# Earlier first-group normalise and transpose in the set-up phase, with tidying of the vector engine's phase-2 body

A Trainium2 kernel in raw Bass, reviewed for correctness before it was run.

## The reference

~~~python
import numpy as np
import jax
import jax.numpy as jnp
def _softmax(x, axis=-1):
    return jax.nn.softmax(x, axis=axis)
def _gelu(x):
    return jax.nn.gelu(x, approximate=True)
def _silu(x):
    return jax.nn.silu(x)
def _sigmoid(x):
    return jax.nn.sigmoid(x)
def _layernorm(x, axis=-1, eps=1e-05):
    m = jnp.mean(x, axis=axis, keepdims=True)
    v = jnp.var(x, axis=axis, keepdims=True)
    return (x - m) / jnp.sqrt(v + eps)
def _scatter_add(tgt, idx, src, axis=0):
    return tgt.at[idx].add(src)
def _segment_sum(src, seg, n):
    return jax.ops.segment_sum(src, seg, n)
kernel_name = 'mk_recurrent_d1_jaxref_r4_b219f5'
def setup_inputs(seed: int=0):
    np.random.seed(seed)
    _w = jnp.asarray
    def _L0_attn_setup():
        import jax, jax.numpy as jnp
        import numpy as np
        BASE_THETA = 0.5
        K_DOP = 0.2
        K_NOR = 0.15
        K_SERO = 0.1
        DIM = 256
        key = jax.random.key(seed)
        ks = jax.random.split(key, 9)
        scale = 1.0 / np.sqrt(DIM)
        x = jax.random.normal(ks[0], (2, 512, DIM), dtype=jnp.float32)
        Wq = jax.random.normal(ks[1], (DIM, DIM), dtype=jnp.float32) * scale
        bq = jnp.zeros((DIM,), dtype=jnp.float32)
        Wk = jax.random.normal(ks[2], (DIM, DIM), dtype=jnp.float32) * scale
        bk = jnp.zeros((DIM,), dtype=jnp.float32)
        Wv = jax.random.normal(ks[3], (DIM, DIM), dtype=jnp.float32) * scale
        bv = jnp.zeros((DIM,), dtype=jnp.float32)
        Wo = jax.random.normal(ks[4], (DIM, DIM), dtype=jnp.float32) * scale
        bo = jnp.zeros((DIM,), dtype=jnp.float32)
        return {'x': x, 'Wq': Wq, 'bq': bq, 'Wk': Wk, 'bk': bk, 'Wv': Wv, 'bv': bv, 'Wo': Wo, 'bo': bo}
    _L0_attn_in = _L0_attn_setup()
    def _L0_ffn_setup():
        import jax, jax.numpy as jnp
        import numpy as np
        TOP_K = 2
        key = jax.random.key(seed)
        k1, k2, k3 = jax.random.split(key, 3)
        B, S, H, E = (4, 512, 256, 8)
        x = jax.random.normal(k1, (B, S, H), dtype=jnp.float32)
        gate_w = jax.random.normal(k2, (E, H), dtype=jnp.float32) / np.sqrt(H)
        gate_b = jnp.zeros((E,), dtype=jnp.float32)
        expert_w = jax.random.normal(k3, (E, H, H), dtype=jnp.float32) / np.sqrt(H)
        expert_b = jnp.zeros((E, H), dtype=jnp.float32)
        return {'x': x, 'gate_w': gate_w, 'gate_b': gate_b, 'expert_w': expert_w, 'expert_b': expert_b}
    _L0_ffn_in = _L0_ffn_setup()
    _d = {'L0_attn_x': _L0_attn_in['x'], 'L0_attn_Wq': _L0_attn_in['Wq'], 'L0_attn_bq': _L0_attn_in['bq'], 'L0_attn_Wk': _L0_attn_in['Wk'], 'L0_attn_bk': _L0_attn_in['bk'], 'L0_attn_Wv': _L0_attn_in['Wv'], 'L0_attn_bv': _L0_attn_in['bv'], 'L0_attn_Wo': _L0_attn_in['Wo'], 'L0_attn_bo': _L0_attn_in['bo'], 'L0_ffn_gate_w': _L0_ffn_in['gate_w'], 'L0_ffn_gate_b': _L0_ffn_in['gate_b'], 'L0_ffn_expert_w': _L0_ffn_in['expert_w'], 'L0_ffn_expert_b': _L0_ffn_in['expert_b']}
    _x0 = _d['L0_attn_x']
    _d['L0_attn_x'] = jax.random.normal(jax.random.fold_in(jax.random.key(seed), 1), (1, 4096, 256), dtype=_x0.dtype)
    del _x0
    return _d
def reference(L0_attn_x, L0_attn_Wq, L0_attn_bq, L0_attn_Wk, L0_attn_bk, L0_attn_Wv, L0_attn_bv, L0_attn_Wo, L0_attn_bo, L0_ffn_gate_w, L0_ffn_gate_b, L0_ffn_expert_w, L0_ffn_expert_b):
    def _L0_attn_ref(x, Wq, bq, Wk, bk, Wv, bv, Wo, bo):
        import jax, jax.numpy as jnp
        import numpy as np
        BASE_THETA = 0.5
        K_DOP = 0.2
        K_NOR = 0.15
        K_SERO = 0.1
        DIM = 256
        q = jnp.einsum('bsd,ed->bse', x, Wq) + bq
        k = jnp.einsum('bsd,ed->bse', x, Wk) + bk
        v = jnp.einsum('bsd,ed->bse', x, Wv) + bv
        qk = jnp.einsum('bsd,btd->bst', q, k)
        theta = BASE_THETA + K_DOP * jax.nn.sigmoid(qk) + K_NOR * jnp.tanh(qk) + K_SERO * jax.nn.relu(qk)
        attn = jax.nn.softmax(theta, axis=-1)
        out = jnp.einsum('bst,btd->bsd', attn, v)
        return jnp.einsum('bsd,ed->bse', out, Wo) + bo
    def _L0_ffn_ref(x, gate_w, gate_b, expert_w, expert_b):
        import jax, jax.numpy as jnp
        import numpy as np
        TOP_K = 2
        gates = jax.nn.softmax(jnp.einsum('bsh,eh->bse', x, gate_w) + gate_b, axis=-1)
        top_gates, top_idx = jax.lax.top_k(gates, TOP_K)
        expert_out = jnp.einsum('bsh,eoh->bseo', x, expert_w) + expert_b
        selected = jnp.take_along_axis(expert_out, top_idx[..., None], axis=2)
        return (selected * top_gates[..., None]).sum(axis=2)
    x = L0_attn_x
    xn = _layernorm(x, axis=-1)
    s = _L0_attn_ref(xn, L0_attn_Wq, L0_attn_bq, L0_attn_Wk, L0_attn_bk, L0_attn_Wv, L0_attn_bv, L0_attn_Wo, L0_attn_bo)
    g = _silu(_L0_ffn_ref(xn, L0_ffn_gate_w, L0_ffn_gate_b, L0_ffn_expert_w, L0_ffn_expert_b))
    x = x + s * g
    return x
_drawn_inputs = setup_inputs
def setup_inputs(seed=0):
    import zlib
    import numpy as np
    out = dict(_drawn_inputs(seed))
    spreads = {'L0_attn_bq': (0.0, 0.8),
     'L0_attn_bk': (0.0, 0.8),
     'L0_attn_bv': (0.0, 0.342),
     'L0_attn_bo': (0.0, 0.342),
     'L0_ffn_gate_b': (0.0, 0.8),
     'L0_ffn_expert_b': (0.0, 0.8)}
    factors = {}
    for name, (base, spread) in spreads.items():
        noise = np.random.default_rng([zlib.crc32(name.encode()), seed]).standard_normal(out[name].shape)
        drawn = base * np.exp(spread * noise) if base else spread * noise
        out[name] = jnp.asarray(drawn.astype(out[name].dtype))
    for name, factor in factors.items():
        out[name] = (out[name] * factor).astype(out[name].dtype)
    return out
~~~

## The kernel before

This version passed the check below.

Parts that the change does not touch are left out, as marked.

~~~python
from contextlib import ExitStack
import concourse.bass as bass
from concourse import mybir
F32 = mybir.dt.float32
F32R = mybir.dt.float32r
I32 = mybir.dt.int32
U32 = mybir.dt.uint32
ALU = mybir.AluOpType
ACT = mybir.ActivationFunctionType
AX = mybir.AxisListType
P = 128
S = 4096
D = 256
KD = D // P
E = 8
NT = S // P
GT = 2
NG = NT // GT
GW = GT * P
BANK = 512
ROW_STEP = 32
ROWS = 3 * ROW_STEP
NE = E * D // BANK
GC = E + 2
CH = 1024
CPT = S // CH
CPB = 2 * CPT
NB = NT // 2
HPC = CH // BANK
EXP_LAG = 5
T_LAG = 6
EPS = 1e-5
RSQRT_MAGIC = float(0x5F3759DF)
def after(engine, semaphore, count):
    if not isinstance(count, int) or count > 0:
        engine.wait_ge(semaphore, count)
def after_both(engine, semaphore, count, done, done_count):
    if not isinstance(count, int):
        count = engine.to_reg(count)
    engine.wait_ge(done, done_count)
    engine.wait_ge(semaphore, count)
def there(index, end):
    return not isinstance(index, int) or 0 <= index < end
class Steps:
    def __init__(self, engine, semaphore):
        self.engine, self.semaphore, self.base, self.n = engine, semaphore, 0, 0
    def count(self, instruction):
        self.n += 1
        instruction.then_inc(self.semaphore, 1)
    def wait(self, behind=0):
        self.engine.wait_ge(self.semaphore, self.base + (self.n - behind))
    def wait_for(self, instruction):
        self.count(instruction)
        self.wait()
def passes(hi, lo, moving_hi, moving_lo):
    return ((hi, moving_hi), (hi, moving_lo), (lo, moving_hi))
def build(nc, x, wq, wk, wv, wo_t, cols, gate_t, gate_b, expert_t, expert_b, bo, out):
    g_dram = nc.dram_tensor("silu_gate_scratch", [S, D], F32).ap()
    x2, out2 = x[0], out[0]
    ctx = ExitStack()
    with ctx:
        def sb(name, shape, dt=F32, where=ctx, side="left"):
            return where.enter_context(nc.sbuf_tensor(name, shape, dt, side=side))
        def ps(name, shape, where):
            return where.enter_context(nc.psum_tensor(name, shape, F32))
        def sem(name):
            return ctx.enter_context(nc.semaphore(name))
# ... lines 68 to 70 left out
        o_bias = sb("o_bias", [P, D])
        r_all = sb("r_all", [P, NT])
        ident = sb("ident", [P, P])
        r_cur = sb("r_cur", [P, 2, 3])
        q_hi = sb("q_hi", [P, KD, GW], F32R)
        q_lo = sb("q_lo", [P, KD, GW], F32R)
        g_sb = sb("g_sb", [P, 2, GT, D])
        ex_ready = sem("ex_ready")
        r_ready, t_ready, hi_done, lo_done = map(sem, ("r_ready", "t_ready", "hi_done", "lo_done"))
        g_stored = sem("g_stored")
        phase12 = ExitStack()
        vg_hi = sb("vg_hi", [P, KD, D + GC], F32R, phase12, "right")
        vg_lo = sb("vg_lo", [P, KD, D + GC], F32R, phase12, "right")
        ew_hi = sb("ew_hi", [P, KD, E * D], F32R, phase12, "right")
        ew_lo = sb("ew_lo", [P, KD, E * D], F32R, phase12, "right")
        eb_rows = sb("eb_rows", [ROWS, D], F32R, phase12, "right")
        g_bias = sb("g_bias", [P, GT, GC], F32, phase12, "right")
        expert_no = sb("expert_no", [P, E], F32, phase12, "right")
        rstd = sb("rstd", [P, NT], F32, phase12, "right")
        shift = sb("shift", [P, NT], F32, phase12, "right")
        w_cols = sb("w_cols", [P, GT, ROWS], F32R, phase12, "right")
        xn = sb("xn", [P, GT, D], F32, phase12, "right")
        xn_ready = sem("xn_ready")
        xn_hi = sb("xn_hi", [P, KD, S], F32R)
        xn_lo = sb("xn_lo", [P, KD, S], F32R)
        x_in = sb("x_in", [P, 2, GT, D], F32, phase12, "right")
        st_hi = sb("st_hi", [P, 2, KD, GW], F32R, phase12, "right")
        st_lo = sb("st_lo", [P, 2, KD, GW], F32R, phase12, "right")
        ps_x = ps("ps_x", [P, KD, GW], phase12)
        ps_v = ps("ps_v", [P, GT, BANK], phase12)
        ps_y = ps("ps_y", [P, GT, D], phase12)
        xt_ready, xt_hi, xt_lo, kept, ew_low = map(sem, ("xt_ready", "xt_hi", "xt_lo", "kept", "ew_low"))
        def query_half(j, half, dst):
            i = 0
            for k in range(KD):
                hi, lo = (a[:, k, half * P:(half + 1) * P] for a in (a_hi, a_lo))
                toks = bass.ds(j * GW, GW)
                for left, right in passes(hi, lo, xn_hi[:, k, toks], xn_lo[:, k, toks]):
                    mm = nc.tensor.matmul(dst, left, right, start=i == 0, stop=i == 3 * KD - 1)
                    i += 1
            mm.then_inc(t_ready, 1)
        def query_high(half, src):
            nc.scalar.activation(q_hi[:, half, :], src, ACT.Identity, bias=q_bias[:, half:half + 1]).then_inc(hi_done, 1)
        def query_low(half, src):
            nc.vector.scalar_tensor_tensor(q_lo[:, half, :], src, q_bias[:, half:half + 1], q_hi[:, half, :].bitcast(F32),
                                           ALU.add, ALU.subtract).then_inc(lo_done, 1)
        def row_terms(tile, par):
            src = r_all[:, bass.ds(tile, 1)]
            for n, factor in enumerate((1.0, 0.5, -1.0)):
                last = nc.vector.tensor_scalar(r_cur[:, par, n:n + 1], src, factor, None, ALU.mult)
            last.then_inc(r_ready, 1)
        def xn_transposes(pe, f):
            pe.wait_ge(xn_ready, f + 1)
            after(pe, xt_lo, f)
# ... lines 125 to 138 left out
        with nc.Block() as block:
            with ExitStack() as ph:
                wq_sb = sb("wq_sb", [P, KD, D], F32, ph)
                wk_sb = sb("wk_sb", [P, KD, D], F32, ph)
                wv_sb = sb("wv_sb", [P, KD, D], F32, ph)
                wo_sb = sb("wo_sb", [P, KD, D], F32, ph)
                cols_sb = sb("cols_sb", [P, KD, 3], F32, ph)
                bq_wide = sb("bq_wide", [P, KD, P], F32, ph)
# ... lines 147 to 153 left out
                expert_i = sb("expert_i", [P, E], I32, ph)
                x_all = sb("x_all", [P, NT, D], F32, ph)
                stats = sb("stats", [P, NT, 6], F32, phase12, "right")
                mean = sb("mean", [P, NT], F32, phase12, "right")
                spread = sb("spread", [P, NT], F32, phase12, "right")
                var = sb("var", [P, NT], F32, phase12, "right")
                newton = sb("newton", [P, NT], F32, phase12, "right")
                ps_a = ps("ps_a", [P, KD, D], ph)
                ps_b = ps("ps_b", [P, KD, D], ph)
                ps_o = ps("ps_o", [P, BANK], ph)
                ps_c = ps("ps_c", [P, BANK], ph)
                eb_in = sem("eb_in")
                qk_in, small_in, big_in = sem("qk_in"), sem("small_in"), [sem("big_in0"), sem("big_in1")]
                pool_const, wide_done = sem("pool_const"), sem("wide_done")
                ew_high = sem("ew_high")
                products, w_hi, w_steps = sem("products"), sem("w_hi"), sem("w_steps")
                SMALL = 5
                EW_PARTS = [(k, slice(h, h + E * D // 2)) for k in range(KD) for h in (0, E * D // 2)]
                XPARTS = 4
                TPP = NT // XPARTS
                x_part = [sem(f"x_part{n}") for n in range(XPARTS)]
                ln_steps, stats_done, shift_ready = [sem("ln_steps0"), sem("ln_steps1")], sem("stats_done"), sem("shift_ready")
                def load_x(engine, n):
                    engine.dma_start(x_all[:, n * TPP:(n + 1) * TPP, :],
                                     x2[n * TPP * P:(n + 1) * TPP * P, :].rearrange("(t p) d -> p t d", p=P)
                                     ).then_inc(x_part[n], 16)
                def normalise_first(f):
                    for t in range(GT):
                        tile = f * GT + t
                        last = nc.scalar.activation(xn[:, t, :], x_all[:, tile, :], ACT.Identity,
                                                    scale=rstd[:, tile:tile + 1], bias=shift[:, tile:tile + 1])
                    last.then_inc(xn_ready, 1)
                def ew_low_part(engine, unit, n):
                    k, half = EW_PARTS[n]
                    engine.wait_ge(ew_high, n + 1)
                    unit.tensor_tensor(ew_lo[:, k, half], ew[:, k, half], ew_hi[:, k, half].bitcast(F32), ALU.subtract
                                       ).then_inc(ew_low, 1)
                def statistics(dve, first_tile, last_tile):
                    dve.wait_ge(x_part[first_tile // TPP], 16)
                    for tile in range(first_tile, last_tile):
                        nc.vector.bn_stats(stats[:, tile, :], x_all[:, tile, :]).then_inc(stats_done, 1)
                def layer_norm_terms(engine, unit, step, first_tile, last_tile):
                    tiles = slice(first_tile, last_tile)
                    even, odd = stats[:, tiles, 1], stats[:, tiles, 4]
                    neg_mean, half_diff, v, g, r = (a[:, tiles] for a in (mean, spread, var, newton, rstd))
                    engine.wait_ge(stats_done, last_tile)
                    unit.tensor_tensor(neg_mean, even, odd, ALU.add)
                    unit.tensor_tensor(half_diff, even, odd, ALU.subtract)
# ... lines 202 to 209 left out
                    for _ in range(3):
# ... lines 211 to 213 left out
                        step.wait_for(unit.tensor_tensor(r, r, g, ALU.mult))
                    unit.tensor_tensor(shift[:, tiles], neg_mean, r, ALU.mult).then_inc(shift_ready, 1)
                @block.sync
                def _(sp):
                    for tile, src in ((cols_sb, cols), (wq_sb, wq), (wk_sb, wk)):
                        sp.dma_start(tile[:], src.rearrange("(k p) n -> p k n", p=P)).then_inc(qk_in, 16)
                    for tile, src in ((wv_sb, wv), (wo_sb, wo_t)):
                        sp.dma_start(tile[:], src.rearrange("(k p) n -> p k n", p=P)).then_inc(small_in, 16)
                    for k in range(KD):
                        sp.dma_start(ew[:, k, :], expert_t[k * P:(k + 1) * P, :]).then_inc(big_in[k], 16)
                    for n in range(1, XPARTS):
                        load_x(sp, n)
                @block.gpsimd
                def _(pool):
                    nc.gpsimd.memset(ident[:], 0.0).then_inc(pool_const, 1)
                    nc.gpsimd.memset(ones[:], 1.0).then_inc(pool_const, 1)
                    nc.gpsimd.iota(expert_i[:], [[1, E]], base=0, channel_multiplier=0).then_inc(pool_const, 1)
                    pool.wait_ge(pool_const, 3)
                    nc.gpsimd.affine_select(out=ident[:], in_=ident[:], compare_op=ALU.not_equal, fill=1.0, base=0,
                                            pattern=[[-1, P]], channel_multiplier=1).then_inc(pool_const, 1)
                    for n in (0, 1, 2):
                        ew_low_part(pool, nc.gpsimd, n)
                @block.tensor
                def _(pe):
                    for acc, left, right, there_sem, count in ((ps_a, wq_sb, wk_sb, qk_in, 3), (ps_b, wv_sb, wo_sb, small_in, SMALL)):
                        pe.wait_ge(there_sem, 16 * count)
                        for h in range(KD):
                            for k in range(KD):
                                mm = nc.tensor.matmul(acc[:, h, :], left[:, k, h * P:(h + 1) * P], right[:, k, :],
                                                      start=k == 0, stop=k == KD - 1)
                        mm.then_inc(products, 1)
                    for n, (left, col) in enumerate(((wk_sb, 0), (wq_sb, 1))):
                        for h in range(KD):
                            for k in range(KD):
                                nc.tensor.matmul(ps_c[:, n * KD + h:n * KD + h + 1], left[:, k, h * P:(h + 1) * P],
                                                 cols_sb[:, k, col:col + 1], start=k == 0, stop=k == KD - 1)
                    pe.wait_ge(pool_const, 4)
                    nc.tensor.matmul(ps_c[:, 8:8 + E], ones[:], gb_sb[:], start=True, stop=True)
                    pe.wait_ge(wide_done, 2)
                    for k in range(KD):
                        mm = nc.tensor.matmul(ps_c[:, 8 + E:9 + E], bq_wide[:, k, :], cols_sb[:, k, 1:2],
                                              start=k == 0, stop=k == KD - 1)
                    mm.then_inc(products, 1)
                    xn_transposes(pe, 0)
                    for k in range(KD):
                        nc.tensor.matmul(ps_o[:, 0:D], bv_wide[:, k, :], wo_sb[:, k, :], start=k == 0, stop=False)
                    nc.tensor.matmul(ps_o[:, 0:D], ones[:], bo_sb[:], start=False, stop=True).then_inc(products, 1)
                @block.scalar
                def _(act):
                    load_x(act, 0)
                    act.dma_start(gw[:, :, 0:E], gate_t.rearrange("(k p) n -> p k n", p=P)).then_inc(small_in, 16)
                    act.dma_start(gb_sb[:], gate_b).then_inc(small_in, 16)
                    act.dma_start(bo_sb[:], bo).then_inc(small_in, 16)
                    act.wait_ge(w_steps, 2)
                    for row in range(0, ROWS, ROW_STEP):
                        act.dma_start(eb[row:row + E, :], expert_b).then_inc(eb_in, 16)
                    def expert_high(n):
                        k, half = EW_PARTS[n]
                        act.wait_ge(big_in[k], 16)
                        nc.scalar.copy(ew_hi[:, k, half], ew[:, k, half]).then_inc(ew_high, 1)
                    act.wait_ge(products, 1)
                    nc.scalar.copy(a_hi[:], ps_a[:]).then_inc(w_hi, 1)
                    expert_high(0)
                    act.wait_ge(products, 2)
                    nc.scalar.copy(vg_hi[:, :, 0:D], ps_b[:]).then_inc(w_hi, 1)
                    act.wait_ge(shift_ready, 1)
                    normalise_first(0)
                    expert_high(1)
                    xn_high(act, 0, 0)
                    expert_high(2)
                    expert_high(3)
                @block.vector
                def _(dve):
                    nc.vector.memset(gw[:, :, E:GC], 0.0).then_inc(w_steps, 1)
                    nc.vector.memset(g_bias[:], 0.0)
                    nc.vector.memset(w_cols[:].bitcast(F32), 0.0)
                    nc.vector.memset(eb[:], 0.0).then_inc(w_steps, 1)
                    dve.wait_ge(pool_const, 3)
                    nc.vector.tensor_copy(expert_no[:], expert_i[:])
                    statistics(dve, 0, TPP)
                    dve.wait_ge(qk_in, 16 * 3)
                    nc.vector.tensor_copy(bq_wide[:], cols_sb[:, :, 0:1].broadcast_to([P, KD, P])).then_inc(wide_done, 1)
                    nc.vector.tensor_copy(bv_wide[:], cols_sb[:, :, 2:3].broadcast_to([P, KD, P])).then_inc(wide_done, 1)
                    layer_norm_terms(dve, nc.vector, Steps(dve, ln_steps[0]), 0, TPP)
                    dve.wait_ge(w_hi, 1)
                    nc.vector.tensor_tensor(a_lo[:], ps_a[:], a_hi[:].bitcast(F32), ALU.subtract)
                    dve.wait_ge(w_hi, 2)
                    nc.vector.tensor_tensor(vg_lo[:, :, 0:D], ps_b[:], vg_hi[:, :, 0:D].bitcast(F32), ALU.subtract)
                    dve.wait_ge(products, 3)
                    dve.wait_ge(w_steps, 2)
                    nc.vector.tensor_copy(q_bias[:], ps_c[:, 0:KD])
                    nc.vector.tensor_copy(gw[:, :, E], ps_c[:, KD:2 * KD]).then_inc(w_steps, 1)
                    for t in range(GT):
                        nc.vector.tensor_copy(g_bias[:, t, 0:E + 1], ps_c[:, 8:9 + E])
                    dve.wait_ge(w_steps, 3)
                    nc.vector.tensor_copy(vg_hi[:, :, D:], gw[:]).then_inc(w_steps, 1)
                    dve.wait_ge(w_steps, 4)
                    nc.vector.tensor_tensor(vg_lo[:, :, D:], gw[:], vg_hi[:, :, D:].bitcast(F32), ALU.subtract)
                    xn_low(dve, 0, 0)
                    dve.wait_ge(eb_in, 16 * 3)
                    nc.vector.tensor_copy(eb_rows[:], eb[:]).then_inc(w_steps, 1)
                    dve.wait_ge(w_steps, 5)
                    low = slice(ROW_STEP, ROW_STEP + E)
                    nc.vector.tensor_tensor(eb_rows[low, :], eb[low, :], eb_rows[low, :].bitcast(F32), ALU.subtract)
                    dve.wait_ge(products, 4)
                    nc.vector.tensor_copy(o_bias[:], ps_o[:, 0:D])
                    statistics(dve, TPP, TPP + TPP // 2)
                    ew_low_part(dve, nc.vector, 3)
            vals = sb("vals", [P, NT, 2 * D], F32R)
            with ExitStack() as ph:
                logits = sb("logits", [P, GT, GC], F32, ph)
                top = sb("top", [P, GT, 8], F32, ph)
                which = sb("which", [P, GT, 8], U32, ph)
                ldiff = sb("ldiff", [P, GT, E], F32, ph)
                gexp = sb("gexp", [P, GT, E], F32, ph)
                gsum = sb("gsum", [P, GT, 1], F32, ph)
                ginv = sb("ginv", [P, GT, 1], F32, ph)
                first = sb("first", [P, GT, E], F32, ph)
                second = sb("second", [P, GT, E], F32, ph)
                wts = sb("wts", [P, 2, GT, E], F32, ph)
                wt_t = sb("wt_t", [ROWS, GW], F32R, ph)
                acc = sb("acc", [P, 2, GT, D], F32, ph)
                tnh = sb("tnh", [P, GT, D], F32, ph)
                ps_e = [ps(f"ps_e{n}", [P, BANK], ph) for n in range(NE)]
                VG = D + GC
                WT = BANK - P
                x_loaded = [sem("x_loaded0"), sem("x_loaded1")]
                gate_steps, ldiff_ready, gexp_ready = map(sem, ("gate_steps", "ldiff_ready", "gexp_ready"))
                w_ready, w_split, wt_ready, wt_sb_ready = map(sem, ("w_ready", "w_split", "wt_ready", "wt_sb_ready"))
                yb_ready, y_done, vg_ready, v_hi, v_lo = map(sem, ("yb_ready", "y_done", "vg_ready", "v_hi", "v_lo"))
                ex_used, tnh_ready, g_ready = map(sem, ("ex_used", "tnh_ready", "g_ready"))
                mix_steps = sem("mix_steps")
                def bodies(engine, body):
                    body(0)
# ... lines 348 to 370 left out
                def _(pool):
# ... lines 372 to 376 left out
                    def body(j):
                        for p in range(2):
                            if there(2 * j + p + 1, NG):
                                keep(2 * j + p + 1, 1 - p)
                            if isinstance(j, int) and 2 * j + p == 1:
                                layer_norm_terms(pool, nc.gpsimd, Steps(pool, ln_steps[1]), TPP, NT)
                    keep(0, 0)
                    bodies(pool, body)
                @block.tensor
                def _(pe):
                    def values_gates(f, par):
# ... lines 388 to 390 left out
                        for t in range(GT):
                            n = 0
                            for k in range(KD):
                                hi, lo = (s[:, par, k, t * P:(t + 1) * P] for s in (st_hi, st_lo))
                                for left, right in passes(hi, lo, vg_hi[:, k, :], vg_lo[:, k, :]):
                                    mm = nc.tensor.matmul(ps_v[:, t, 0:VG], left, right, start=n == 0, stop=n == 3 * KD - 1)
                                    n += 1
# ... lines 398 to 446 left out
                def _(act):
# ... lines 448 to 456 left out
                    def weights_t(u):
                        act.wait_ge(wt_ready, u + 1)
                        after(act, yb_ready, u)
                        nc.scalar.copy(wt_t[:].rearrange("e (t p) -> e t p", p=P), ps_v[0:ROWS, :, WT:BANK]
                                       ).then_inc(wt_sb_ready, 1)
                    def split_v(f):
                        after_both(act, vg_ready, f + 1, w_hi, 2)
                        nc.scalar.copy(vals[:, bass.ds(f * GT, GT), 0:D], ps_v[:, :, 0:D]).then_inc(v_hi, 1)
# ... lines 465 to 467 left out
                    def tanh_acc(u, par):
                        act.wait_ge(y_done, u + 1)
                        after(act, g_ready, u)
                        nc.scalar.activation(tnh[:], acc[:, par], ACT.Tanh).then_inc(tnh_ready, 1)
                    def body(j):
                        for p in range(2):
# ... lines 474 to 495 left out
                def _(dve):
                    mix = Steps(dve, mix_steps)
                    gate = Steps(dve, gate_steps)
                    def gate_logits(f):
                        dve.wait_ge(v_hi, f + 1)
                        gate.count(nc.vector.tensor_tensor(logits[:], ps_v[:, :, D:VG], g_bias[:], ALU.add))
                    def gate_order(f):
                        gate.wait()
                        nc.vector.tensor_scalar(r_all[:, bass.ds(f * GT, GT)], logits[:, :, E], 1.0, None, ALU.mult)
                        for t in range(GT):
                            last = nc.vector.max(top[:, t, :], logits[:, t, 0:E])
                        gate.count(last)
                    def gate_experts(f):
                        gate.wait()
                        nc.vector.tensor_tensor(ldiff[:], logits[:, :, 0:E], top[:, :, 0:1].broadcast_to([P, GT, E]),
                                                ALU.subtract).then_inc(ldiff_ready, 1)
                        for t in range(GT):
                            last = nc.vector.max_index(which[:, t, :], top[:, t, :], logits[:, t, 0:E])
                        gate.count(last)
                    def gate_two(f):
                        dve.wait_ge(gexp_ready, f + 1)
                        gate.count(nc.vector.tensor_reduce(gsum[:], gexp[:], AX.X, ALU.add))
                        gate.wait()
                        for t in range(GT):
# ... lines 520 to 522 left out
                        nc.vector.reciprocal(ginv[:], gsum[:])
                        gate.count(last)
                    def gate_sum(f):
                        gate.wait()
                        gate.count(nc.vector.tensor_tensor(first[:], first[:], second[:], ALU.add))
                    def gate_weights(f, par):
                        gate.wait()
                        nc.vector.scalar_tensor_tensor(wts[:, par], first[:], 0.5, ginv[:].broadcast_to([P, GT, E]),
                                                       ALU.mult, ALU.mult).then_inc(w_ready, 1)
                    def gate_high(f, par):
                        dve.wait_ge(w_ready, f + 1)
                        after(dve, wt_ready, f)
                        for part in (0, 1):
                            col = part * ROW_STEP
                            last = nc.vector.tensor_copy(w_cols[:, :, col:col + E], wts[:, par])
                        gate.count(last)
                    def gate_low(f, par):
                        gate.wait()
                        nc.vector.tensor_tensor(w_cols[:, :, 2 * ROW_STEP:2 * ROW_STEP + E], wts[:, par],
                                                w_cols[:, :, 0:E].bitcast(F32), ALU.subtract).then_inc(w_split, 1)
                    def split_v(f):
                        nc.vector.tensor_tensor(vals[:, bass.ds(f * GT, GT), D:2 * D], ps_v[:, :, 0:D],
                                                vals[:, bass.ds(f * GT, GT), 0:D].bitcast(F32), ALU.subtract
                                                ).then_inc(v_lo, 1)
                    def expert(u, par, n):
# ... lines 548 to 554 left out
                                dve.wait_ge(ex_used, u * GT * NE + (m - GT + 1))
                        else:
                            mix.wait(behind=GT - 1 - t)
                        a, y, w = acc[:, par, t, :], ps_e[m % NE][:, half * D:(half + 1) * D], wts[:, par, t, e:e + 1]
                        if e == 0:
                            new = nc.vector.tensor_scalar(a, y, w, None, ALU.mult)
                        else:
                            new = nc.vector.scalar_tensor_tensor(a, y, w, a, ALU.mult, ALU.add)
                        if half == 0:
                            mix.count(new)
                        else:
                            new.then_inc(ex_used, 1)
                    def add_bias(u, par):
                        dve.wait_ge(yb_ready, u + 1)
                        dve.wait_ge(ex_used, u * 2 * NE + 2 * NE)
                        nc.vector.tensor_tensor(acc[:, par], ps_y[:], acc[:, par], ALU.add).then_inc(y_done, 1)
                    def silu(u, par):
                        dve.wait_ge(tnh_ready, u + 1)
                        after(dve, g_stored, 16 * u)
                        nc.vector.scalar_tensor_tensor(g_sb[:, par], tnh[:], 1.0, acc[:, par], ALU.add, ALU.mult
                                                       ).then_inc(g_ready, 1)
                    norm_work = {
                        (0, 4): lambda: statistics(dve, TPP + TPP // 2, 2 * TPP),
                        (0, 11): lambda: statistics(dve, 2 * TPP, 2 * TPP + TPP // 2),
                        (1, 3): lambda: statistics(dve, 2 * TPP + TPP // 2, 3 * TPP),
                        (1, 7): lambda: statistics(dve, 3 * TPP, 3 * TPP + TPP // 2),
                        (1, 11): lambda: statistics(dve, 3 * TPP + TPP // 2, NT),
                    }
                    def body(j):
                        for p in range(2):
                            u, f = 2 * j + p, 2 * j + p + 1
                            more, earlier = there(f, NG), there(u - 1, NG)
                            between = {
                                1: lambda: earlier and silu(u - 1, 1 - p),
                                3: lambda: more and gate_logits(f),
                                4: lambda: more and gate_order(f),
                                5: lambda: more and split_v(f),
                                6: lambda: more and gate_experts(f),
                                8: lambda: more and gate_two(f),
                                9: lambda: more and gate_sum(f),
                                10: lambda: more and gate_weights(f, 1 - p),
                                11: lambda: more and gate_high(f, 1 - p),
                                12: lambda: more and gate_low(f, 1 - p),
                            }
                            if earlier:
                                add_bias(u - 1, 1 - p)
                            if more:
                                xn_low(dve, f, 1 - p)
                            for n in range(GT * E):
                                expert(u, p, n)
                                if n in between:
                                    between[n]()
                                if n == E and not more:
                                    dve.wait_ge(hi_done, KD)
                                    for half in range(KD):
                                        query_low(half, ps_x[:, half, :])
                                    row_terms(0, 0)
                                if isinstance(u, int) and u < 2 and (u, n) in norm_work:
                                    norm_work[u, n]()
                    gate_logits(0)
                    gate_order(0)
                    gate_experts(0)
                    split_v(0)
                    gate_two(0)
                    gate_sum(0)
                    gate_weights(0, 0)
                    gate_high(0, 0)
                    gate_low(0, 0)
                    steps = (mix, gate)
                    ahead = [s.n for s in steps]
                    body(0)
                    per_body = [s.n - n for s, n in zip(steps, ahead)]
                    with dve.Fori(1, NG // 2 - 1) as j:
                        for s, n, by in zip(steps, ahead, per_body):
                            s.base, s.n = j * by, n
                        body(j)
                        assert [s.n for s in steps] == [n + by for n, by in zip(ahead, per_body)]
                    for s, n, by in zip(steps, ahead, per_body):
                        s.base, s.n = 0, n + by * (NG // 2 - 1)
                    body(NG // 2 - 1)
                    add_bias(NG - 1, (NG - 1) % 2)
                    silu(NG - 1, (NG - 1) % 2)
            phase12.close()
            with ExitStack() as ph:
                ring = sb("ring", [P, CPB, CH], F32, ph)
                th = sb("th", [P, 2, CH], F32, ph)
                tz = sb("tz", [P, 2, CH], F32, ph)
                p_hi = sb("p_hi", [P, 2, BANK], F32R, ph)
                p_lo = sb("p_lo", [P, 2, BANK], F32R, ph)
                cmax = sb("cmax", [P, 2, CPT], F32, ph)
                nmax = sb("nmax", [P, 2], F32, ph)
# ... lines 646 to 653 left out
                y_out = g_sb[:, 0]
                ps_s = ps("ps_s", [P, 2, CH], ph)
                ps_t = ps("ps_t", [P, 2, BANK], ph)
                ps_o3 = ps("ps_o3", [P, 2, 2 * D], ph)
                xg_loaded = [sem("xg_loaded0"), sem("xg_loaded1")]
                y_stored = [sem("y_stored0"), sem("y_stored1")]
                scores, tanh_done, a_done, b_done, max_done = map(sem, ("scores", "tanh_done", "a_done", "b_done", "max_done"))
                nmax_done, bias_ready, exp_done, pv_done = map(sem, ("nmax_done", "bias_ready", "exp_done", "pv_done"))
                rsum_done, rinv_ready, o_lo_ready, out_read = map(sem, ("rsum_done", "rinv_ready", "o_lo_ready", "out_read"))
                fin_steps, y_ready = sem("fin_steps"), sem("y_ready")
                PER_BODY = 2 * CPB + KD
                def t_use(j, c, half):
                    q_uses = 2 if not isinstance(j, int) or j < NB else 2 - KD
                    before = 0
                    if c < 0:
                        c, before = c + CPB, PER_BODY
                    return j * PER_BODY + (2 * (c - T_LAG) + half + q_uses - before)
                def q_use(j, half):
                    if isinstance(j, int) and j == 0:
                        return half
                    return j * PER_BODY + (t_use(-1, CPB - 1, 1) + 1 + half)
# ... lines 675 to 682 left out
                def _(sp):
                    def load(i, par):
                        after(sp, y_ready, i - 1)
                        if isinstance(i, int) and i == 0:
                            sp.wait_ge(g_stored, 16 * NG)
                            sp.wait_ge(scores, 1)
# ... lines 689 to 700 left out
                    for p in range(2):
                        sp.wait_ge(y_stored[p], 16 * NT // 2)
                @block.tensor
                def _(pe):
# ... lines 705 to 774 left out
                def _(act):
# ... lines 776 to 784 left out
                    def body(j):
                        for c in range(CPB):
                            s = CPB * j + c
                            if there(s - EXP_LAG, NB * CPB):
                                e = (c - EXP_LAG) % CPB
                                tile = 2 * j + (c - EXP_LAG) // CPT
                                if e % CPT == 0:
                                    act.wait_ge(bias_ready, tile + 1)
                                    after(act, rinv_ready, tile - 1)
                                nc.scalar.activation(ring[:, e], ring[:, e], ACT.Exp, scale=0.1,
# ... lines 795 to 820 left out
                def _(dve):
# ... lines 822 to 829 left out
                    def body(j):
                        for c in range(CPB):
# ... lines 832 to 849 left out
                            if score_there:
# ... lines 851 to 853 left out
                                if k % CPT == CPT - 1:
                                    dve.wait_ge(max_done, s)
                                    nc.vector.tensor_reduce(nmax[:, par:par + 1], cmax[:, par], AX.X, ALU.max,
                                                            negate=True).then_inc(nmax_done, 1)
                                    dve.wait_ge(nmax_done, tile + 1)
                                    after(dve, exp_done, CPT * (tile - 1))
                                    nc.vector.tensor_scalar(e_bias[:, par:par + 1], nmax[:, par:par + 1], 0.1, None,
# ... lines 861 to 897 left out
def kernel(**inputs):
# ... lines 899 to 918 left out
    for name, a in arrays.items():
        a = np.ascontiguousarray(a)
        feeds[f"in_{name}"] = a
        args.append(nc.dram_tensor(f"in_{name}", a.shape, mybir.dt.from_np(a.dtype), kind="ExternalInput").ap())
    out = nc.dram_tensor("out_y", [1, S, D], F32, kind="ExternalOutput").ap()
# ... lines 924 to 927 left out
~~~

## The change

The change shortens the set-up phase by starting token group 0 sooner. ScalarE normalises it before splitting the value/output product, and TensorE transposes it straight after the two big weight products, ahead of the small bias products. VectorE finishes the last low part of the expert weights before the next LayerNorm statistics. The dictionaries of lambdas in the phase-2 body become plain conditionals, an unused constant goes and long lines are split, with the schedule meant to stay the same.

~~~diff
--- before.py
+++ after.py
@@ -25,9 +25,8 @@
 CH = 1024
 CPT = S // CH
 CPB = 2 * CPT
 NB = NT // 2
-HPC = CH // BANK
 EXP_LAG = 5
 T_LAG = 6
 EPS = 1e-5
 RSQRT_MAGIC = float(0x5F3759DF)
@@ -171,9 +170,10 @@
                 EW_PARTS = [(k, slice(h, h + E * D // 2)) for k in range(KD) for h in (0, E * D // 2)]
                 XPARTS = 4
                 TPP = NT // XPARTS
                 x_part = [sem(f"x_part{n}") for n in range(XPARTS)]
-                ln_steps, stats_done, shift_ready = [sem("ln_steps0"), sem("ln_steps1")], sem("stats_done"), sem("shift_ready")
+                ln_steps = [sem("ln_steps0"), sem("ln_steps1")]
+                stats_done, shift_ready = sem("stats_done"), sem("shift_ready")
                 def load_x(engine, n):
                     engine.dma_start(x_all[:, n * TPP:(n + 1) * TPP, :],
                                      x2[n * TPP * P:(n + 1) * TPP * P, :].rearrange("(t p) d -> p t d", p=P)
                                      ).then_inc(x_part[n], 16)
@@ -234,15 +234,17 @@
                     for n in (0, 1, 2):
                         ew_low_part(pool, nc.gpsimd, n)
                 @block.tensor
                 def _(pe):
-                    for acc, left, right, there_sem, count in ((ps_a, wq_sb, wk_sb, qk_in, 3), (ps_b, wv_sb, wo_sb, small_in, SMALL)):
-                        pe.wait_ge(there_sem, 16 * count)
+                    for acc, left, right, loaded, loads in (
+                            (ps_a, wq_sb, wk_sb, qk_in, 3), (ps_b, wv_sb, wo_sb, small_in, SMALL)):
+                        pe.wait_ge(loaded, 16 * loads)
                         for h in range(KD):
                             for k in range(KD):
                                 mm = nc.tensor.matmul(acc[:, h, :], left[:, k, h * P:(h + 1) * P], right[:, k, :],
                                                       start=k == 0, stop=k == KD - 1)
                         mm.then_inc(products, 1)
+                    xn_transposes(pe, 0)
                     for n, (left, col) in enumerate(((wk_sb, 0), (wq_sb, 1))):
                         for h in range(KD):
                             for k in range(KD):
                                 nc.tensor.matmul(ps_c[:, n * KD + h:n * KD + h + 1], left[:, k, h * P:(h + 1) * P],
@@ -253,9 +255,8 @@
                     for k in range(KD):
                         mm = nc.tensor.matmul(ps_c[:, 8 + E:9 + E], bq_wide[:, k, :], cols_sb[:, k, 1:2],
                                               start=k == 0, stop=k == KD - 1)
                     mm.then_inc(products, 1)
-                    xn_transposes(pe, 0)
                     for k in range(KD):
                         nc.tensor.matmul(ps_o[:, 0:D], bv_wide[:, k, :], wo_sb[:, k, :], start=k == 0, stop=False)
                     nc.tensor.matmul(ps_o[:, 0:D], ones[:], bo_sb[:], start=False, stop=True).then_inc(products, 1)
                 @block.scalar
@@ -273,12 +274,12 @@
                         nc.scalar.copy(ew_hi[:, k, half], ew[:, k, half]).then_inc(ew_high, 1)
                     act.wait_ge(products, 1)
                     nc.scalar.copy(a_hi[:], ps_a[:]).then_inc(w_hi, 1)
                     expert_high(0)
+                    act.wait_ge(shift_ready, 1)
+                    normalise_first(0)
                     act.wait_ge(products, 2)
                     nc.scalar.copy(vg_hi[:, :, 0:D], ps_b[:]).then_inc(w_hi, 1)
-                    act.wait_ge(shift_ready, 1)
-                    normalise_first(0)
                     expert_high(1)
                     xn_high(act, 0, 0)
                     expert_high(2)
                     expert_high(3)
@@ -316,10 +317,10 @@
                     low = slice(ROW_STEP, ROW_STEP + E)
                     nc.vector.tensor_tensor(eb_rows[low, :], eb[low, :], eb_rows[low, :].bitcast(F32), ALU.subtract)
                     dve.wait_ge(products, 4)
                     nc.vector.tensor_copy(o_bias[:], ps_o[:, 0:D])
+                    ew_low_part(dve, nc.vector, 3)
                     statistics(dve, TPP, TPP + TPP // 2)
-                    ew_low_part(dve, nc.vector, 3)
             vals = sb("vals", [P, NT, 2 * D], F32R)
             with ExitStack() as ph:
                 logits = sb("logits", [P, GT, GC], F32, ph)
                 top = sb("top", [P, GT, 8], F32, ph)
@@ -572,46 +573,47 @@
                         dve.wait_ge(tnh_ready, u + 1)
                         after(dve, g_stored, 16 * u)
                         nc.vector.scalar_tensor_tensor(g_sb[:, par], tnh[:], 1.0, acc[:, par], ALU.add, ALU.mult
                                                        ).then_inc(g_ready, 1)
-                    norm_work = {
-                        (0, 4): lambda: statistics(dve, TPP + TPP // 2, 2 * TPP),
-                        (0, 11): lambda: statistics(dve, 2 * TPP, 2 * TPP + TPP // 2),
-                        (1, 3): lambda: statistics(dve, 2 * TPP + TPP // 2, 3 * TPP),
-                        (1, 7): lambda: statistics(dve, 3 * TPP, 3 * TPP + TPP // 2),
-                        (1, 11): lambda: statistics(dve, 3 * TPP + TPP // 2, NT),
-                    }
                     def body(j):
                         for p in range(2):
                             u, f = 2 * j + p, 2 * j + p + 1
                             more, earlier = there(f, NG), there(u - 1, NG)
-                            between = {
-                                1: lambda: earlier and silu(u - 1, 1 - p),
-                                3: lambda: more and gate_logits(f),
-                                4: lambda: more and gate_order(f),
-                                5: lambda: more and split_v(f),
-                                6: lambda: more and gate_experts(f),
-                                8: lambda: more and gate_two(f),
-                                9: lambda: more and gate_sum(f),
-                                10: lambda: more and gate_weights(f, 1 - p),
-                                11: lambda: more and gate_high(f, 1 - p),
-                                12: lambda: more and gate_low(f, 1 - p),
-                            }
                             if earlier:
                                 add_bias(u - 1, 1 - p)
                             if more:
                                 xn_low(dve, f, 1 - p)
                             for n in range(GT * E):
                                 expert(u, p, n)
-                                if n in between:
-                                    between[n]()
-                                if n == E and not more:
+                                if n == 1 and earlier:
+                                    silu(u - 1, 1 - p)
+                                if n == 3 and more:
+                                    gate_logits(f)
+                                if n == 4 and more:
+                                    gate_order(f)
+                                if n == 5 and more:
+                                    split_v(f)
+                                if n == 6 and more:
+                                    gate_experts(f)
+                                if n == 8 and more:
+                                    gate_two(f)
+                                if n == 9 and more:
+                                    gate_sum(f)
+                                if n == 10 and more:
+                                    gate_weights(f, 1 - p)
+                                if n == 11 and more:
+                                    gate_high(f, 1 - p)
+                                if n == 12 and more:
+                                    gate_low(f, 1 - p)
+                                if n == 8 and not more:
                                     dve.wait_ge(hi_done, KD)
                                     for half in range(KD):
                                         query_low(half, ps_x[:, half, :])
                                     row_terms(0, 0)
-                                if isinstance(u, int) and u < 2 and (u, n) in norm_work:
-                                    norm_work[u, n]()
+                                if isinstance(u, int) and u < 2:
+                                    tile = {(0, 4): 12, (0, 11): 16, (1, 3): 20, (1, 7): 24, (1, 11): 28}.get((u, n))
+                                    if tile:
+                                        statistics(dve, tile, tile + TPP // 2)
                     gate_logits(0)
                     gate_order(0)
                     gate_experts(0)
                     split_v(0)
~~~

## The check

The check is the build for the chip, then a run in the instruction-level simulator with its race detector on. The run must end, and the outputs must be finite and agree with the reference within bounds. The ways it can end:

A. it passes
B. a data race: two accesses to the same memory (SBUF, PSUM or DRAM) that nothing orders, a PSUM bank conflict among them
C. a semaphore race: a wait that different increments can meet, or an increment or clear that is not ordered with a wait and can change what the wait sees
D. deadlock or hang: instructions wait on each other for ever, whether the build finds the cycle, the simulator stops, or the run times out
E. NaN or inf turns up in an output or on the way
F. wrong values: finite, but they differ from the reference by more than the check allows
G. a read of memory that was never written or still holds another tile's data, or an access out of bounds
H. the build refuses the kernel: no space, an operand or instruction that the hardware rules do not allow, or a check of the builder such as low-precision accumulation
I. the chip stops the program with an error

## The review, before the run

**`ident`, the moved transposes.** This is the riskiest place. GpSimd writes `ident` twice. First comes `memset(ident[:], 0.0)`, the first `pool_const` increment. Then, after `pool.wait_ge(pool_const, 3)`, comes `affine_select(out=ident[:], ...)`, the fourth.

TensorE reads `ident` as the identity operand of the transposes in `xn_transposes`. The visible head of that helper waits only on `xn_ready` and, for f > 0, `xt_lo`.

In the old order `pe.wait_ge(pool_const, 4)` stood before `xn_transposes(pe, 0)`. That wait ordered the diagonal fill before the first transpose. The `ones` product beside it needs only count 2, so count 4 was there for `ident`. Now `xn_transposes(pe, 0)` comes right after the `ps_a`/`ps_b` products, and the wait for 4 follows it.

A transitive order could still save it, so each chain into the transposes is followed:
- `xn_ready` 1 comes from ScalarE's `normalise_first(0)`, behind `shift_ready` 1, `products` 1, `big_in[0]` and `w_steps` 2.
- `shift_ready` comes from VectorE's `layer_norm_terms`. VectorE's only wait on GpSimd before it is `dve.wait_ge(pool_const, 3)`. Count 3 covers two memsets and the iota, not `affine_select`.
- `qk_in`, `small_in`, `big_in` and `x_part` are DMA completions from the SP and ACT queues, with no tie to GpSimd.
- GpSimd's next signals are `ew_low` increments. No visible wait on the path to `xn_ready` uses them.

So nothing orders GpSimd's write of `ident` before TensorE's read. In simulated time the fill probably lands long before statistics and Newton steps finish, so the values would likely be right. A happens-before detector still reports the pair. A `pool_const` wait in the omitted lines of the helper would close this.

**Deadlock.** The early `xn_ready` wait needs ScalarE, which needs `products` 1 (already issued) and `shift_ready`. VectorE reaches `shift_ready` before its `products` 3 wait, so there is no cycle. `expert_high(3)` follows `xn_high(act, 0, 0)`, whose transposes are already ahead on TensorE. VectorE's earlier `ew_low_part(..., 3)` is therefore met.

**Semaphore counts.** `products` still counts 1 to 4 in TensorE order. `w_hi` is still 1 for `a_hi` and 2 for `vg_hi`. `ew_low` still totals 3 + 1. `stats_done` rises in the same tile order.

**Weights and PSUM.** VectorE's `vg_lo` waits for `w_hi` 2 and precedes `xn_low(dve, 0, 0)`, so delaying `vg_hi` is safe. `ps_a`, `ps_b`, `ps_c`, `ps_o` and `ps_x` take one bank each, `ps_v` two and `ps_y` one. That is 8 banks, so moving the transposes shares none.

**Buffer reuse by `vals`.** `vals` may reuse set-up SBUF such as `wq_sb` and `wk_sb`. ScalarE's first write to `vals` waits for `vg_ready`, which TensorE signals after its delayed `ps_c` and `ps_o` products in program order. VectorE's read of `ew` only moves earlier.

**Phase-2 body.** The conditionals fire at the same n with the same arguments. The table gives 12, 16, 20, 24 and 28, each plus `TPP // 2` = 4, matching the old five ranges and ending at 32. `n == 8` equals the old `n == E`. The `mix` and `gate` step counts per body do not change. `tile` is local to `body`.

**`HPC`.** It has no visible use. A use in omitted phase-3 lines would be a NameError at build, which is unlikely.

**Numerics and uninitialised reads.** No arithmetic changes. `ident` has at least its memset ordered through count 3, so NaN is unlikely.

Least trusted place: `xn_transposes(pe, 0)` standing ahead of `pe.wait_ge(pool_const, 4)`.

A 12%, B 79%, C 2%, D 1%, E 0.5%, F 1.5%, G 1%, H 2.5%, I 0.5%.

Forecast: B.

## The result

The version failed with a data race.

~~~text
RaceCondition: Single-core race (core 0)
READ(ident) without proper synchronization with prior op WRITE(ident) which is Pool instruction #9, but this READ is only synchronized with Pool instructions through #8.
Prior Instruction I-68 :  PL TensorScalarAffineSelect out=[dt.float32@ident_set:[[128, 128], [1, 128]]] in=[R[Pool_val_1065353216_69], dt.float32@ident_set:[[128, 128], [1, 128]]] base=0 pattern=[[-1, 128]] channel_multiplier=1 compare_op=AluOpType.not_equal fill_value=nan  update:S[pool_const]++1
Current Instruction I-90 :  PE Matmult wait:S[xn_ready]>=1 out=[dt.float32@ps_x_set:[[512, 128], [1, 128]]] in=[dt.float32@ident_set:[[128, 128], [1, 128]], dt.float32@xn_set:[[512, 128], [1, 128]]] start_tensor_calc=True stop_tensor_calc=True is_transpose=True tile_size=(128, 128) tile_position=(0, 0) 
~~~

## The repair

A later version passed the same check. Against the failing version:

~~~diff
--- before.py
+++ after.py
@@ -237,25 +237,25 @@
                 def _(pe):
                     for acc, left, right, loaded, loads in (
                             (ps_a, wq_sb, wk_sb, qk_in, 3), (ps_b, wv_sb, wo_sb, small_in, SMALL)):
                         pe.wait_ge(loaded, 16 * loads)
                         for h in range(KD):
                             for k in range(KD):
                                 mm = nc.tensor.matmul(acc[:, h, :], left[:, k, h * P:(h + 1) * P], right[:, k, :],
                                                       start=k == 0, stop=k == KD - 1)
                         mm.then_inc(products, 1)
+                    pe.wait_ge(pool_const, 4)
                     xn_transposes(pe, 0)
                     for n, (left, col) in enumerate(((wk_sb, 0), (wq_sb, 1))):
                         for h in range(KD):
                             for k in range(KD):
                                 nc.tensor.matmul(ps_c[:, n * KD + h:n * KD + h + 1], left[:, k, h * P:(h + 1) * P],
                                                  cols_sb[:, k, col:col + 1], start=k == 0, stop=k == KD - 1)
-                    pe.wait_ge(pool_const, 4)
                     nc.tensor.matmul(ps_c[:, 8:8 + E], ones[:], gb_sb[:], start=True, stop=True)
                     pe.wait_ge(wide_done, 2)
                     for k in range(KD):
                         mm = nc.tensor.matmul(ps_c[:, 8 + E:9 + E], bq_wide[:, k, :], cols_sb[:, k, 1:2],
                                               start=k == 0, stop=k == KD - 1)
                     mm.then_inc(products, 1)
                     for k in range(KD):
                         nc.tensor.matmul(ps_o[:, 0:D], bv_wide[:, k, :], wo_sb[:, k, :], start=k == 0, stop=False)
                     nc.tensor.matmul(ps_o[:, 0:D], ones[:], bo_sb[:], start=False, stop=True).then_inc(products, 1)
~~~

## Which parts matter

Each of these was run through the same check:

- only the part of the repair at lines 246 to 246 (from `xn_transposes(pe, 0)`) of the failing version: passed the check
- only the part of the repair at lines 252 to 252 (from `pe.wait_ge(pool_const, 4)`) of the failing version: failed with a data race, as before

## Why

**The fault.** GpSimd builds `ident` in two writes. First comes `nc.gpsimd.memset(ident[:], 0.0).then_inc(pool_const, 1)`. After `pool.wait_ge(pool_const, 3)` comes `affine_select(out=ident[:], ...)`, which puts 1.0 on the diagonal and gives the fourth increment. `pool_const` at 4 is the increment that marks the identity as finished.

TensorE reads `ident` as an operand of the transposes issued by `xn_transposes(pe, 0)`. Before the change that call stood below `pe.wait_ge(pool_const, 4)` in TensorE's program. That wait looks as if it belongs to the `ones` product printed under it. It also ordered the diagonal fill before the transposes.

The change moves the call above the `ps_c` products and leaves the wait where it was. A wait later in an engine's stream cannot order a read that the engine issues earlier.

**How the message comes about.** The reading instruction carries `wait:S[xn_ready]>=1`, so its ordering has to come through that semaphore or through earlier TensorE waits.
- `xn_ready` comes from ScalarE's `normalise_first(0)`, behind `act.wait_ge(shift_ready, 1)`.
- `shift_ready` comes from VectorE's `layer_norm_terms`.
- VectorE's only earlier wait on GpSimd is `dve.wait_ge(pool_const, 3)`, which covers the two memsets and the `iota` but not the fill.
- TensorE's earlier waits, on `qk_in` and `small_in`, count DMA completions.

The checker therefore finds the read ordered only "through #8", while the `TensorScalarAffineSelect` is "Pool instruction #9". This agrees with the chain ending at count 3. The numbering of GpSimd's instructions is not printed, so which one is #8 is an inference.

**The repair.** It makes two edits.
- It adds `pe.wait_ge(pool_const, 4)` directly before `xn_transposes(pe, 0)`. Alone, this passed the check.
- It deletes the old `pe.wait_ge(pool_const, 4)` above the `ones` product. Alone, this failed with the same race. With the new wait earlier in the same program, the old one is redundant, and removing it is tidying.

The added wait is a cure and does not merely silence the check. In the code shown `pool_const` receives exactly four increments, and the fourth is attached to the fill itself, so the count of 4 cannot be met before the fill completes. It adds no cycle: the fill waits only on GpSimd's own first three increments.

**What has nothing to do with it.** ScalarE's earlier `normalise_first(0)`, VectorE's earlier `ew_low_part(dve, nc.vector, 3)`, the unrolled `between` table, the removed `HPC` and the renamed loop variables all stay in the repaired version, which passes. Moving the transposes earlier also passes the check once the wait goes with them.

**Not settled.** No run shows whether the transposes on a chip would have read a finished or an unfinished identity. Group 0's values without the wait are unknown.

## On a chip

It can do harm: the Trainium skill's "The Big Picture" says engines synchronise only through semaphores and calls unsynchronised access to the same memory a real hazard. If TensorE came first it would multiply by an `ident` whose diagonal was still partly or wholly zero, and group 0's transposed activations would be wrong with nothing in the shown code to catch it. The long chain behind `xn_ready` may make the fill win in practice, but nothing shown guarantees or measures that.

## The review in hindsight

The review named the fault and chose the right letter. The deciding step was to ask what the moved call had lost by standing above `pe.wait_ge(pool_const, 4)`. It then asked whether any other chain replaced that wait.

It followed `xn_ready` back through `shift_ready` to VectorE and stopped at `dve.wait_ge(pool_const, 3)`, noting that "Count 3 covers two memsets and the iota, not `affine_select`". The tool's "only synchronized with Pool instructions through #8", one short of the fill at #9, is consistent with that gap.

It also separated likely timing from ordering: the fill would probably land early, yet a happens-before check still reports the pair. It left one way out, a `pool_const` wait in the omitted helper lines, and the run shows that none covering the fill is there. Its findings on deadlock, counts and the rewritten phase-2 body agree with the repaired version passing with those parts unchanged. No real flaw stands out.

## What to carry to other kernels

When a block of instructions moves up within one engine's program, list every wait it used to stand behind and every buffer it reads. A wait printed next to one consumer may also be the only order for a later one.
Follow the remaining semaphore chain back to the exact count it guarantees: here a chain through count 3 covered the first write of `ident` and missed the second.
A buffer written in two steps is not ready before its last step has completed, and a wait that stays behind below the moved read does not order that read.
